# A change to a kernel

A Trainium2 kernel in raw Bass. Each change is traced through the code before it is run; then its result is given, and at the end why.

## The inputs

The reference program's inputs, by name, type and shape:

~~~text
x: float32 [2, 1024, 256]
cond_1024: float32 [2, 256]
L0_cond_weight: float32 [256, 256]
L0_ffn_W_in: float32 [256, 1024]
L0_ffn_b_in: float32 [1024]
L0_ffn_W_out: float32 [1024, 256]
L0_ffn_b_out: float32 [256]
L1_cond_W_f: float32 [256, 256]
L1_cond_b_f: float32 [256]
L1_cond_W_i: float32 [256, 256]
L1_cond_b_i: float32 [256]
L1_cond_W_h: float32 [256, 256]
L1_cond_b_h: float32 [256]
L1_ffn_gate_weight: float32 [8, 256]
L1_ffn_shared_gate_up: float32 [1876, 256]
L1_ffn_shared_down: float32 [256, 938]
L1_ffn_experts_gate_up: float32 [8, 1876, 256]
L1_ffn_experts_down: float32 [8, 256, 938]
~~~

## The kernel

This version passes the check below. Parts that the changes do not touch are left out, as marked.

~~~python
import concourse.bass as bass
from concourse import mybir
from contextlib import ExitStack
F32 = mybir.dt.float32
F16 = mybir.dt.float16
BF16 = mybir.dt.bfloat16
I32 = mybir.dt.int32
U32 = mybir.dt.uint32
ALU = mybir.AluOpType
ACT = mybir.ActivationFunctionType
AX = mybir.AxisListType
ABSMAX = bass.bass_isa.ReduceOp.absmax
P = 128
BATCH, SEQ, D = 2, 1024, 256
TOK = BATCH * SEQ
DC = D // P
FF = 1024
FC = FF // P
E = 8
TOPK = 2
I = 938
IC = -(-I // P)
HALF = I // 2
PAIRS = 2 * DC
DU = IC * D // PAIRS
PAIR = I + DU
SHIFT = PAIR
EW = PAIRS * PAIR
BANK = 512
BLK = 512
NB = TOK // BLK
PAIRS_H = NB * FC // 2
T = TOK // P
JT = TOPK * TOK // P + E
KT = T + JT
RING = 5
ROUTED = (T - 1) // RING
LAST = (KT - 1) // RING
FIRST_LATE = 2
SPLIT_TO = ROUTED + E - FIRST_LATE
assert 1 + ROUTED * RING == T and 1 + LAST * RING == KT
ROW = D + 4
INV, WGT, DST = D, D + 1, D + 2
SLOTS = (JT + 1) * P
OUTR = TOK + P
SHARED_SLOT = E - 1
ROUND = 1.5 * 2.0 ** 23
ROUND256 = ROUND * 256
EPS = 1e-8
TINY = 1e-30
TOP = 2.0 ** 14
STEPS = 4
BESIDE = {10: [(0, 1)], 11: [(0, 2)], 12: [(0, 3)], 13: [(1, 0), (1, 1)], 14: [(1, 2)], 15: [(1, 3)]}
SENDS = {9 + n: range(8 * n, 8 * n + 8) for n in range(4)}
TURN = (6, 7)
LOGITS, CHOOSE, PLACE = 6, 8, 9
LOGIT_BANKS = (2, 1)
def adaln_ffn_moe(nc, x_t, cond_t, cond_w, w_in_t, w_out, bias, rec_w, gate_w, experts, out):
    moved = nc.dram_tensor("moved_rows", (SLOTS, ROW), F32, kind="Internal").ap()
    ctx = ExitStack()
    with ctx:
        def sb(name, shape, dt=F32):
            return ctx.enter_context(nc.sbuf_tensor(name, shape, dt))
        def sem(name):
            return ctx.enter_context(nc.semaphore(name))
        W = sb("weight_slots", [P, SHIFT + E * EW])
        Wh = W[:].bitcast(F16)
        def chunks(ap, c):
            return ap.rearrange("p (c n) -> p c n", c=c)
        def raw(e):
            return e * EW + SHIFT
        NX = DC * TOK
        x0 = chunks(W[:, 0:NX], DC)
        condw = chunks(W[:, NX:NX + DC * D], DC)
        condw_b = W[:, NX + DC * D:NX + 3 * DC * D].rearrange("p (b c n) -> p b c n", b=BATCH, c=DC)
        condw2 = chunks(W[:, NX + 3 * DC * D:NX + 4 * DC * D], DC)
        at = raw(1)
        win_raw = chunks(W[:, at:at + FC * D], FC)
        wout_q = W[:, at:at + FC * D // 2].bitcast(F16).rearrange("p (c n) -> p c n", c=FC)
        at += FC * D
# ... lines 81 to 83 left out
        at = raw(2)
# ... lines 85 to 89 left out
        def hid(b, f):
            g = raw(5) - FC * TOK + (b * FC + f) * BLK
            return W[:, g:g + BLK]
        def hid_pair(m):
            g = raw(5) - FC * TOK + 2 * m * BLK
            return W[:, g:g + 2 * BLK]
        def hid_halves(m):
            g = raw(5) - FC * TOK + 2 * (m - 2) * BLK
            return Wh[:, 2 * g:2 * g + 4 * BLK].rearrange("p (q h n) -> p q h n", q=2, h=2)
        assert raw(5) - FC * TOK - 4 * BLK >= raw(1) + 2 * FC * D
        def gsum(b, c):
            g = at + b * BLK // SEQ * (T // BATCH * ROW) + (b % (SEQ // BLK) * DC + c) * BLK
            return W[:, g:g + BLK]
# ... lines 103 to 106 left out
        rt = chunks(W[:, a5:a5 + 8 * P], 8)
# ... lines 108 to 119 left out
        bia = sb("bia", [P, 16])
# ... lines 121 to 126 left out
        before = sb("before", [P, P], BF16)
# ... lines 128 to 146 left out
        tile_v = sb("tile_v", [1, KT + 1], I32)
# ... lines 148 to 153 left out
        winv = sb("winv", [P, 2, E + 1])
        xin = sb("xin", [P, RING, ROW])
        gup_inv = sb("gup_inv", [P, KT + 1])
        out_wgt = sb("out_wgt", [P, KT + 1])
        y_scale = sb("y_scale", [P, KT])
        dst = sb("dst", [P, KT + 1], I32)
        xT = sb("xT", [P, 2, DC, P], F16)
        work = sb("work", [P, 2 * I])
        silu = work[:, 0:I].rearrange("p (b n) -> p b n", b=2)
        h = work[:, I:2 * I]
        x0_hi = chunks(work[:, 0:DC * BLK], DC)
        x1r = chunks(work[:, 0:4 * D], 4)
        h_inv = sb("h_inv", [P, 3])
        hn = sb("hn", [P, IC * P])
        h_T = sb("h_T", [P, 2, IC, P], F16)
        yb = sb("yb", [P, RING, D])
        idx = sb("idx", [P, RING], U32)
        ps = ctx.enter_context(nc.psum_tensor("ps", [P, 8 * BANK], F32))
        def bank(b, a=0, n=BANK):
            return ps[:, b * BANK + a:b * BANK + a + n]
        def unit_views(slot, p, unit):
            a = slot * EW + (p * PAIR + unit * I)
            n = (I, DU)[unit]
            return W[:, bass.ds(a + SHIFT, n)], Wh[:, bass.ds(a * 2, n)], Wh[:, bass.ds(a * 2 + n, n)]
        ld_cond = sem("ld_cond")
        ld_small = sem("ld_small")
        ld_win = sem("ld_win")
        ld_wout = sem("ld_wout")
        ld_shared = sem("ld_shared")
        consts = sem("consts")
        ident_ok = sem("ident_ok")
        blank_ok = sem("blank_ok")
        blank_out = sem("blank_out")
        dve_step = sem("dve_step")
        pool_step = sem("pool_step")
# ... lines 189 to 234 left out
        logits_kept = sem("logits_kept")
        shifted = sem("shifted")
        exp_done = sem("exp_done")
        chosen_ready = sem("chosen_ready")
        rank_done = sem("rank_done")
# ... lines 240 to 251 left out
        low_done = sem("low_done")
        split_done = sem("split_done")
        xT_raw = sem("xT_raw")
        xT_ready = sem("xT_ready")
        meta_ready = sem("meta_ready")
        g_done = sem("g_done")
        u_done = sem("u_done")
        silu_ready = sem("silu_ready")
        h_ready = sem("h_ready")
        h_step = sem("h_step")
        yscale_ready = sem("yscale_ready")
        hn_ready = sem("hn_ready")
        t_done = sem("t_done")
        hT_high = sem("hT_high")
        hT_low = sem("hT_low")
        d_done = sem("d_done")
        y_ready = sem("y_ready")
        idx_ready = sem("idx_ready")
        add_turn = sem("add_turn")
        added = sem("added")
        ld_x = [sem(f"ld_x{b}") for b in range(NB)]
        stored = [sem(f"stored{u}") for u in range(4)]
        xin_ready = [sem(f"xin_ready{u}") for u in range(RING)]
        ld_exp = [sem(f"ld_exp{e}") for e in range(ROUTED)]
        ld_late = sem("ld_late")
        block = ctx.enter_context(nc.Block())
        @block.sync
        def _(sp):
            sp.dma_start(cond[:], cond_t).then_inc(ld_cond, 16)
            sp.dma_start(condw, cond_w).then_inc(ld_cond, 16)
            for b in range(NB):
                t = slice(b * BLK, (b + 1) * BLK)
                sp.dma_start(x1[:, :, t], x_t[:, :, t]).then_inc(ld_x[b], 16)
            sp.dma_start(win_raw, w_in_t).then_inc(ld_win, 16)
            sp.dma_start(bia[:], bias).then_inc(ld_small, 16)
            sp.dma_start(wout, w_out).then_inc(ld_wout, 16)
            sp.dma_start(recw, rec_w).then_inc(ld_small, 16)
            sp.dma_start(gatew[:], gate_w).then_inc(ld_small, 16)
            sp.dma_start(W[:, raw(SHARED_SLOT):raw(SHARED_SLOT) + EW], experts[E]).then_inc(ld_shared, 16)
            sp.wait_ge(blank_ok, 1)
            sp.dma_start(moved.rearrange("(j p) n -> p j n", p=P),
                         blank.unsqueeze(1).to_broadcast([P, JT + 1, ROW])).then_inc(blank_out, 16)
            def load_expert(e):
                sp.dma_start(W[:, raw(e):raw(e) + EW], experts[e]).then_inc(ld_exp[e], 16)
            sp.wait_ge(xq_ready, NB)
            sp.wait_ge(xs_mm, NB * DC)
            load_expert(0)
            sp.wait_ge(mm2_done, NB * DC)
# ... lines 300 to 303 left out
            def load_x(j, u):
                sp.dma_start(xin[:, u, :], moved[bass.ds(j * P, P), :]).then_inc(xin_ready[u], 16)
            def load_late(e):
                if e > FIRST_LATE:
                    sp.wait_ge(ld_late, 16 * (e - FIRST_LATE))
                sp.dma_start(W[:, raw(e):raw(e) + EW], experts[e]).then_inc(ld_late, 16)
            sp.wait_ge(hid_ready, BATCH * DC)
            load_late(2)
# ... lines 312 to 338 left out
            load_x(JT, 0)
            sp.wait_ge(xin_ready[0], 16 * (JT // RING + 1))
            sp.wait_ge(added, 16 * (KT + 2))
        @block.gpsimd
        def _(pool):
            G = nc.gpsimd
# ... lines 345 to 353 left out
            G.memset(hn[:, I:IC * P], 0.0).then_inc(consts, 1)
            G.memset(tile_v[0:1, 0:T], 0).then_inc(consts, 1)
            G.memset(tile_at[0:1, 0:T], 2 * SHARED_SLOT * EW).then_inc(consts, 1)
            pool.wait_ge(pool_step, 5)
            G.affine_select(out=ident[:], in_=ident[:], compare_op=ALU.not_equal, fill=1.0, base=0,
# ... lines 359 to 364 left out
            G.tensor_copy(iota_f[:], iota_i[:]).then_inc(consts, 1)
            pool.wait_ge(ident_ok, 1)
            G.tensor_copy(ident_h[:], ident[:]).then_inc(consts, 1)
            pool.wait_ge(blank_ok, 1)
            for q in range(2):
                G.dma_start(out[TOK + q * 64:TOK + q * 64 + 64, :], blank[q * 64:q * 64 + 64, 0:D])\
                    .then_inc(added, 16)
            pool.wait_ge(xmax_part, 1)
            G.partition_all_reduce(amax[:, 9:10], amax[:, 8:9], P, ABSMAX).then_inc(xmax_all, 1)
            pool.wait_ge(ld_small, 16 * 3)
            pool.wait_ge(xs_mm, NB * DC)
            for c in range(DC):
                G.tensor_scalar(x1[:, c, :], x1[:, c, :], b_out[:, c:c + 1], 1.0, ALU.add, ALU.mult)\
                    .then_inc(xb_ready, 1)
            pool.wait_ge(wstat_ready, 1)
            pool.wait_ge(wint_done, 2 * DC)
            for f in range(FC):
                G.tensor_scalar(wout[:, f, :], wout[:, f, :], wstat[:, 6, f:f + 1], ROUND, ALU.mult, ALU.add)\
                    .then_inc(wq_step, 1)
            pool.wait_ge(wq_step, FC)
            G.tensor_scalar(wout, wout, ROUND + 127.0, ROUND - 128.0, ALU.min, ALU.max).then_inc(wq_step, 1)
            pool.wait_ge(wq_step, FC + 1)
            G.tensor_scalar(wout_q, wout, -ROUND, 1.0, ALU.add, ALU.mult).then_inc(woutq_ready, 1)
            pool.wait_ge(wtop_part, 1)
            G.partition_all_reduce(wtop[:, 1:2], wtop[:, 0:1], P, ABSMAX).then_inc(wtop_all, 1)
            def full_max(v):
                pool.wait_ge(wmax_part, v + 1)
                pool.sem_inc(max_turn, 1)
                G.partition_all_reduce(all_max[:], own_max[:], P, ABSMAX).then_inc(wmax_all, 1)
# ... lines 394 to 397 left out
            for n in range(NB * FC):
                pool.wait_ge(hclamp, n // 2 + 1)
                G.tensor_scalar(hid(*divmod(n, FC)), hid(*divmod(n, FC)), -ROUND, wsf[:, n % FC:n % FC + 1],
                                ALU.add, ALU.mult).then_inc(hscaled, 1)
            pool.wait_ge(wscale_ready, 1)
# ... lines 403 to 416 left out
            def add(i, u):
                G.tensor_copy(idx[:, u:u + 1].bitcast(I32), dst[:, bass.ds(i, 1)]).then_inc(idx_ready, 1)
                pool.wait_ge(y_ready, i + 1)
                pool.wait_ge(added, (i + 2) * 16)
                pool.wait_ge(idx_ready, i + 1)
                pool.sem_inc(add_turn, 1)
                G.indirect_dma_start(out, bass.IndirectOffsetOnAxis(ap=idx[:, u:u + 1], axis=0), yb[:, u, :],
                                     None, compute_op=ALU.add).then_inc(added, 16)
# ... lines 425 to 454 left out
        def _(act):
            A = nc.scalar.activation
# ... lines 457 to 474 left out
            for b in range(NB):
                t = slice(b * BLK, (b + 1) * BLK)
                A(x0[:, :, t], x0[:, :, t], ACT.Identity, bias=big[:, 0:1], scale=sc[:, 2:3]).then_inc(xround, 1)
            for g in range(NB * FC):
                b, f = divmod(g, FC)
# ... lines 480 to 483 left out
            for m in range(PAIRS_H + 2):
                if m < PAIRS_H:
                    A(hid_pair(m), hid_pair(m), ACT.Identity, bias=big[:, 0:1], scale=sc[:, 4:5]).then_inc(hround, 1)
                if m >= 2:
                    act.wait_ge(hscaled, 2 * (m - 1))
# ... lines 489 to 492 left out
            def gates(n):
                b, c = divmod(n, DC)
                t = slice(b * BLK, (b + 1) * BLK)
                act.wait_ge(rec_done, n + 1)
                a = 3 * (n % 2)
                A(fgate[:, c, t], bank(a), ACT.Sigmoid, bias=b_rec[:, 0, c:c + 1])
                A(igate[:, c, t], bank(a + 1), ACT.Sigmoid, bias=b_rec[:, 1, c:c + 1])
                A(cand[:, c, t], bank(a + 2), ACT.Identity, bias=b_rec[:, 2, c:c + 1]).then_inc(gates_done, 1)
            for n in range(NB * DC):
                gates(n)
# ... lines 503 to 507 left out
            def drain_rows(t0):
                for t in range(t0, t0 + 4):
                    act.wait_ge(rowt_done, t0 + 4)
                    if t >= 4:
                        act.wait_ge(rows_ready, t - 3)
                    A(hrow[:, t % 4, :], bank(t // 2 % 2, t % 2 * D, D), ACT.Copy).then_inc(rows_raw, 1)
            drain_rows(0)
            drain_rows(4)
            gate_ps = ps[:, 0:2 * BANK].rearrange("p (b n) -> p b n", b=2)[:, :, 0:HALF]
            def silu_of(k, first=False):
                act.wait_ge(g_done, k + 1)
                act.wait_ge(meta_ready, k + 1)
                if not first:
                    act.wait_ge(h_ready, k)
                A(silu, gate_ps, ACT.Silu, scale=gup_inv[:, bass.ds(k, 1)]).then_inc(silu_ready, 1)
            def drain_y(i, u):
                act.wait_ge(d_done, i + 1)
                act.wait_ge(yscale_ready, i + 1)
                A(yb[:, u, :], bank(6, 0, D), ACT.Copy, scale=y_scale[:, bass.ds(i, 1)]).then_inc(y_ready, 1)
            def drain_x(k):
                act.wait_ge(xT_raw, k + 1)
                A(xT[:].rearrange("p s c t -> p (s c t)"), bank(7, 0, D).bitcast(F16), ACT.Copy).then_inc(xT_ready, 1)
            def high_h(k):
                act.wait_ge(t_done, k + 1)
                A(h_T[:, 0].rearrange("p c t -> p (c t)"), ps[:, 4 * BANK:6 * BANK], ACT.Copy).then_inc(hT_high, 1)
            def norm_h(k):
                act.wait_ge(h_step, k * 3 + 3)
                A(hn[:, 0:I], h, ACT.Copy, scale=h_inv[:, 2:3]).then_inc(hn_ready, 1)
            def high_halves(e, step):
                v = e + 1
                act.wait_ge(wscale_ready, v + 1)
                for p in range(2 * step - 4, 2 * step - 2):
                    for unit in range(2):
                        src, hi, _ = unit_views(e, p, unit)
                        act.wait_ge(low_done, v * (2 * PAIRS) + (2 * p + unit + 1))
                        A(hi, src, ACT.Copy, scale=wscale[:, unit:unit + 1]).then_inc(high_done, 1)
            drain_x(0)
            for u in range(4):
                act.wait_ge(stored[u], 16 * T // 4)
            for k in range(T):
                silu_of(k, k == 0)
                if k in TURN:
                    drain_rows(T // 2 + 4 * TURN.index(k))
                drain_x(k + 1)
                if k >= 2:
                    if k >= 2 + RING:
                        act.wait_ge(added, (k + 1 - RING) * 16 + 16)
                    drain_y(k - 2, (k - 2) % RING)
                if k >= 1:
                    high_h(k - 1)
                if k == 0:
                    act.wait_ge(consts, 11)
                norm_h(k)
                if k == CHOOSE:
                    act.wait_ge(shifted, 1)
                    A(rt[:, 1, :], rt[:, 0, :], ACT.Exp).then_inc(exp_done, 1)
                for e, step in BESIDE.get(k, ()):
                    if step >= 2:
                        high_halves(e, step)
            for steps, splits in (((ROUTED, SPLIT_TO), True), ((SPLIT_TO, LAST), False)):
                with act.Fori(*steps) as q:
                    for u in range(RING):
                        k = q * RING + (u + 1)
                        silu_of(k)
                        drain_x(q * RING + (u + 2))
                        act.wait_ge(added, (q * RING + (u + 3 - RING)) * 16)
                        drain_y(q * RING + (u - 1), (u - 1) % RING)
                        high_h(q * RING + u)
                        norm_h(k)
                        if splits and u in (2, 3):
                            high_halves(q - (ROUTED - FIRST_LATE), u)
            act.wait_ge(added, 16 * (KT - RING + 1))
            drain_y(KT - 2, (KT - 2) % RING)
            high_h(KT - 1)
            act.wait_ge(added, 16 * (KT - RING + 2))
            drain_y(KT - 1, (KT - 1) % RING)
        @block.vector
        def _(dve):
            steps = [0]
            def then(ins):
                steps[0] += 1
                ins.then_inc(dve_step, 1)
                dve.wait_ge(dve_step, steps[0])
            V = nc.vector
# ... lines 592 to 601 left out
            def weight_scale(w, a):
                then(V.tensor_reduce(wstat[:, a, :], w, AX.X, ALU.max, apply_absolute_value=True))
                then(V.tensor_scalar(wstat[:, a, :], wstat[:, a, :], EPS, None, ALU.max))
                then(V.reciprocal(wstat[:, a + 1, :], wstat[:, a, :]))
                V.tensor_scalar(wstat[:, a + 2, :], wstat[:, a + 1, :], 127.0, None, ALU.mult)
                return V.tensor_scalar(wstat[:, a + 3, :], wstat[:, a, :], 1.0 / 127.0, None, ALU.mult)
# ... lines 608 to 616 left out
            for b in range(NB):
                for c in range(DC):
# ... lines 619 to 622 left out
                    if n == 2:
                        dve.wait_ge(ld_wout, 16)
                        weight_scale(wout, 4).then_inc(wstat_ready, 1)
                        dve.wait_ge(wstat_ready, 1)
                        V.tensor_reduce(wtop[:, 0:1], wstat[:, 7, :], AX.X, ALU.max).then_inc(wtop_part, 1)
            then(ins)
            V.tensor_reduce(amax[:, 8:9], amax[:, 0:8], AX.X, ALU.max).then_inc(xmax_part, 1)
            dve.wait_ge(xmax_all, 1)
            then(V.tensor_scalar(sc[:, 0:1], amax[:, 9:10], EPS, None, ALU.max))
# ... lines 632 to 635 left out
            for b in range(NB):
                t = slice(b * BLK, (b + 1) * BLK)
                dve.wait_ge(xround, b + 1)
                then(V.tensor_scalar(x0[:, :, t], x0[:, :, t], ROUND - 32768.0, ROUND + 32767.0, ALU.max, ALU.min))
                then(V.tensor_scalar(x0_hi, x0[:, :, t], ROUND, ROUND256, ALU.subtract, ALU.add))
                then(V.tensor_scalar(xq[:, 0, :, t], x0_hi, ROUND256, None, ALU.subtract))
                V.scalar_tensor_tensor(xq[:, 1, :, t], x0[:, :, t], ROUND, xq[:, 0, :, t], ALU.subtract,
                                       ALU.subtract).then_inc(xq_ready, 1)
            def maxima(slot, half):
                pairs = W[:, bass.ds(raw(slot) + half * 2 * PAIR, 2 * PAIR)].rearrange("p (q n) -> p q n", q=2)
                V.tensor_reduce(part_max[:, 0, half:half + 1], pairs[:, :, 0:I], AX.XY, ALU.max,
                                apply_absolute_value=True)
                V.tensor_reduce(part_max[:, 1, half:half + 1], pairs[:, :, I:PAIR], AX.XY, ALU.max,
                                apply_absolute_value=True).then_inc(max_step, 1)
            def own_maximum(v):
                dve.wait_ge(max_step, v * 2 + 2)
                V.tensor_reduce(own_max[:], part_max[:], AX.X, ALU.max).then_inc(wmax_part, 1)
            def weight_scales(v):
                dve.wait_ge(wmax_all, v + 1)
                col = bass.ds(v, 1)
                V.tensor_scalar(winv[:, :, col], all_max[:].unsqueeze(2), TINY, 1.0 / TOP, ALU.max, ALU.mult)
                V.tensor_scalar(winv_now[:], all_max[:], TINY, 1.0 / TOP, ALU.max, ALU.mult).then_inc(winv_ready, 1)
                dve.wait_ge(winv_ready, v + 1)
                V.reciprocal(wscale[:], winv_now[:]).then_inc(wscale_ready, 1)
                dve.wait_ge(wscale_ready, v + 1)
            for n in range(NB * FC):
                b, f = divmod(n, FC)
                dve.wait_ge(gelu_done, n + 1)
                if n in (20, 26):
                    dve.wait_ge(ld_shared, 16)
                    maxima(SHARED_SLOT, int(n == 26))
                if n == 27:
                    own_maximum(0)
                if n == 30:
                    weight_scales(0)
                ins = V.tensor_reduce(amax[:, 10 + n:11 + n], hid(b, f), AX.X, ALU.max,
                                      apply_absolute_value=True)
            then(ins)
            V.tensor_reduce(amax[:, 42:43], amax[:, 10:42], AX.X, ALU.max).then_inc(hmax_part, 1)
            dve.wait_ge(hmax_all, 1)
            then(V.tensor_scalar(sc[:, 5:6], amax[:, 43:44], EPS, None, ALU.max))
            then(V.reciprocal(sc[:, 6:7], sc[:, 5:6]))
            V.tensor_scalar(sc[:, 7:8], sc[:, 5:6], 1.0 / 32767.0, None, ALU.mult)
# ... lines 679 to 684 left out
            def split_hidden(m):
                if m < PAIRS_H:
                    dve.wait_ge(hround, m + 1)
                    V.tensor_scalar(hid_pair(m), hid_pair(m), ROUND + 32767.0, ROUND - 32768.0, ALU.min, ALU.max)\
                        .then_inc(hclamp, 1)
                if m >= 2:
                    dve.wait_ge(hhigh, m - 1)
                    halves = hid_halves(m - 2)
                    V.tensor_tensor(halves[:, :, 1, :], hid_pair(m - 2).rearrange("p (q n) -> p q n", q=2),
                                    halves[:, :, 0, :], ALU.subtract).then_inc(hq_ready, 1)
            def drain_x1(b):
                dve.wait_ge(xb_ready, DC)
                for c in range(DC):
                    g = DC * b + c
                    t = slice(b * BLK, (b + 1) * BLK)
                    dve.wait_ge(mm2_done, g + 1)
                    V.scalar_tensor_tensor(x1[:, c, t], bank(g), wtop[:, 3:4], x1[:, c, t], ALU.mult, ALU.add)\
                        .then_inc(x1_ready, 1)
            def low_halves(slot, v, pairs):
                for p in pairs:
                    for unit in range(2):
                        src, hi, lo = unit_views(slot, p, unit)
                        dve.wait_ge(high_done, v * (2 * PAIRS) + (2 * p + unit + 1))
                        V.scalar_tensor_tensor(lo, src, wscale[:, unit:unit + 1], hi, ALU.mult, ALU.subtract)\
                            .then_inc(low_done, 1)
                if p == PAIRS - 1:
                    dve.wait_ge(low_done, v * (2 * PAIRS) + (2 * PAIRS + 2))
                    dve.sem_inc(split_done, 1)
            def weight_step(e, step):
                if step < 2:
                    maxima(e, step)
                    if step == 1:
                        own_maximum(e + 1)
                else:
                    low_halves(e, e + 1, range(2 * step - 4, 2 * step - 2))
# ... lines 720 to 728 left out
            def gate_sum(b, c):
                t = slice(b * BLK, (b + 1) * BLK)
                n = DC * b + c + 1
                dve.wait_ge(gates_done, n)
                then(V.scalar_tensor_tensor(gsum(b, c), fgate[:, c, t], EPS, igate[:, c, t], ALU.add, ALU.add))
                V.reciprocal(gsum(b, c), gsum(b, c)).then_inc(inv_ready, 1)
            def recur(bb, c):
                t = slice(bb * SEQ, (bb + 1) * SEQ)
                dve.wait_ge(decay_ready, DC * (bb + 1) * (SEQ // BLK))
                f = fgate[:, c, t]
                V.tensor_tensor_scan(hT[:, c, t], f, f, cond[:, c, bb:bb + 1], ALU.mult, ALU.bypass)
                dve.wait_ge(info_ready, DC * (bb + 1) * (SEQ // BLK))
                suffix = cand[:, c, t]
                then(V.tensor_tensor_scan(suffix[:, ::-1], f[:, ::-1], f[:, ::-1], 1.0, ALU.mult, ALU.bypass))
                i = igate[:, c, t]
                then(V.tensor_tensor(i, i, suffix, ALU.mult))
                then(V.tensor_tensor_scan(suffix, i, i, 0.0, ALU.add, ALU.bypass))
                V.tensor_tensor(hT[:, c, t], hT[:, c, t], suffix, ALU.add).then_inc(hid_ready, 1)
# ... lines 747 to 763 left out
            def keep_logits(half):
                dve.wait_ge(logits_done, half + 1)
                V.tensor_copy(rt[:, 7, half * P // 2:(half + 1) * P // 2], bank(LOGIT_BANKS[half], 0, P // 2)).then_inc(logits_kept, 1)
                dve.wait_ge(logits_kept, half + 1)
            def take_shared_meta(k):
                dve.wait_ge(rows_ready, k + 1)
                V.tensor_tensor(gup_inv[:, k:k + 1], rows[:, k, INV:INV + 1], winv[:, 0, 0:1], ALU.mult)
                V.tensor_copy(out_wgt[:, k:k + 1], winv[:, 1, 0:1])
                V.tensor_copy(dst[:, k:k + 1], rowid[:, k:k + 1]).then_inc(meta_ready, 1)
# ... lines 773 to 785 left out
            def te(i):
                return rt[:, i, :].rearrange("p (t e) -> p t e", e=E)
            def per_tile(i):
                return r1[:, i, :].unsqueeze(2).to_broadcast([P, T, E])
            def choose():
                logits = te(7)
                then(V.tensor_reduce(r1[:, 0, :], logits, AX.X, ALU.max))
                V.tensor_tensor(te(0), logits, per_tile(0), ALU.subtract).then_inc(shifted, 1)
                dve.wait_ge(exp_done, 1)
                then(V.tensor_reduce(r1[:, 1, :], te(1), AX.X, ALU.add))
                then(V.reciprocal(r1[:, 2, :], r1[:, 1, :]))
# ... lines 797 to 815 left out
            def keep_ranks():
                dve.wait_ge(rank_done, 1)
                V.tensor_copy(te(7), bank(0, 0, P).rearrange("p (t e) -> p t e", e=E))
                V.tensor_copy(rt[:, 5, :].rearrange("p (e t) -> p e t", e=E),
                              bank(0, P, P).rearrange("p (t e) -> p e t", e=E)).then_inc(ranks_kept, 1)
                dve.wait_ge(ranks_kept, 1)
            def place():
# ... lines 823 to 827 left out
                then(V.tensor_scalar(r8[:, 1, :], r8[:, 0, :], ROUND, ROUND, ALU.add, ALU.subtract))
                then(V.tensor_scalar(r8[:, 2, :], r8[:, 1, :], 1.0, None, ALU.max))
                then(V.tensor_tensor_scan(r8[:, 3, :], r8[:, 2, :], r8[:, 2, :], 0.0, ALU.add, ALU.bypass))
                then(V.tensor_tensor(r8[:, 4, :], r8[:, 3, :], r8[:, 2, :], ALU.subtract))
                then(V.tensor_scalar(r8[:, 5, :], r8[:, 4, :], float(P), None, ALU.mult))
                then(V.tensor_tensor(rt[:, 5, :], rt[:, 6, :], rt[:, 5, :], ALU.subtract))
                then(V.tensor_tensor(te(7), te(7), et.rearrange("p e t -> p t e"), ALU.add))
                then(V.tensor_tensor(te(7), te(7), r8[:, 5, :].unsqueeze(1).to_broadcast([P, T, E]), ALU.add))
                for k in range(TOPK):
                    then(V.tensor_tensor(te(3 + k), te(3 + k), te(7), ALU.mult))
                    then(V.tensor_reduce(topf[:, k, :], te(3 + k), AX.X, ALU.add))
                V.tensor_copy(slot_of[:], topf[:])
                V.tensor_copy(rows[:, :, WGT:WGT + 1], r1[:, 6, :].unsqueeze(2)).then_inc(route_ready, 1)
                then(V.tensor_tensor(owner_f, r8[0:1, 3, :].unsqueeze(1).to_broadcast([1, JT + 1, E]),
                                     iota_f[0:1, :].unsqueeze(2).to_broadcast([1, JT + 1, E]), ALU.is_le))
                then(V.tensor_reduce(owner_r[:], owner_f, AX.X, ALU.add))
                then(V.tensor_scalar(owner_r[:], owner_r[:], E - 1.0, None, ALU.min))
                V.tensor_scalar(tile_v[0:1, T:KT + 1], owner_r[:], 1.0, None, ALU.add)
                V.tensor_scalar(tile_at[0:1, T:KT + 1], owner_r[:], 2.0 * EW, None, ALU.mult).then_inc(owner_ready, 1)
            up_ps = ps[:, 2 * BANK:4 * BANK].rearrange("p (b n) -> p b n", b=2)[:, :, 0:HALF]
            def times_up(k, first=False):
                dve.wait_ge(u_done, k + 1)
                dve.wait_ge(silu_ready, k + 1)
                if not first:
                    dve.wait_ge(hn_ready, k)
                V.tensor_tensor(h.rearrange("p (b n) -> p b n", b=2), silu, up_ps, ALU.mult).then_inc(h_ready, 1)
                dve.wait_ge(h_ready, k + 1)
                V.tensor_reduce(h_inv[:, 0:1], h, AX.X, ALU.max, apply_absolute_value=True).then_inc(h_step, 1)
                dve.wait_ge(h_step, k * 3 + 1)
                V.tensor_scalar(h_inv[:, 1:2], h_inv[:, 0:1], TINY, 1.0 / TOP, ALU.max, ALU.mult).then_inc(h_step, 1)
                dve.wait_ge(h_step, k * 3 + 2)
                V.reciprocal(h_inv[:, 2:3], h_inv[:, 1:2]).then_inc(h_step, 1)
                one = bass.ds(k, 1)
                V.scalar_tensor_tensor(y_scale[:, one], h_inv[:, 1:2], gup_inv[:, one], out_wgt[:, one], ALU.mult,
                                       ALU.mult).then_inc(yscale_ready, 1)
            def take_meta(k, u, loaded, v):
                dve.wait_ge(*loaded)
                one = bass.ds(k, 1)
                V.tensor_tensor(gup_inv[:, one], xin[:, u, INV:INV + 1], winv[:, 0, bass.ds(v, 1)], ALU.mult)
                V.tensor_tensor(out_wgt[:, one], xin[:, u, WGT:WGT + 1], winv[:, 1, bass.ds(v, 1)], ALU.mult)
                V.tensor_copy(dst[:, one], xin[:, u, DST:DST + 1].bitcast(I32)).then_inc(meta_ready, 1)
            def low_h(k):
                dve.wait_ge(hT_high, k + 1)
                V.tensor_tensor(h_T[:, 1].rearrange("p c t -> p (c t)"), ps[:, 4 * BANK:6 * BANK],
                                h_T[:, 0].rearrange("p c t -> p (c t)"), ALU.subtract).then_inc(hT_low, 1)
            def scales_of(k):
                return dve.value_load(tile_v[0:1, bass.ds(k, 1)], min_val=0, max_val=E)
            for k in range(T):
                times_up(k, k == 0)
# ... lines 877 to 880 left out
                else:
                    take_meta(T, 0, (xin_ready[0], 16), scales_of(T))
                if k < 4:
                    gate_sum(2 + k // 2, k % 2)
                elif k < 6:
                    recur(1, k - 4)
                if k in TURN:
                    make_rows(T // 2 + 4 * TURN.index(k))
                if k == CHOOSE:
                    choose()
                beside = BESIDE.get(k, ())
                for e, step in beside:
                    if step < 2:
                        if step == 0:
                            dve.wait_ge(ld_exp[e], 16)
                        weight_step(e, step)
                    if step == 2:
                        weight_scales(e + 1)
                if k >= 1:
                    low_h(k - 1)
                if k == PLACE:
                    keep_ranks()
                    place()
                for e, step in beside:
                    if step >= 2:
                        weight_step(e, step)
            for steps_, splits in (((ROUTED, SPLIT_TO), True), ((SPLIT_TO, LAST), False)):
                with dve.Fori(*steps_) as q:
                    for u in range(RING):
                        k = q * RING + (u + 1)
                        times_up(k)
                        i = q * RING + (u + 2)
                        more, v = divmod(u + 1, RING)
                        take_meta(i, v, (xin_ready[v], (q + (more + 1 - ROUTED)) * 16), scales_of(i))
                        e = q - (ROUTED - FIRST_LATE)
                        if splits and u < 2:
                            if u == 0:
                                dve.wait_ge(ld_late, (q - (ROUTED - 1)) * 16)
                            weight_step(e, u)
                        if splits and u == 2:
                            weight_scales(q + (FIRST_LATE - ROUTED + 1))
                        low_h(q * RING + u)
                        if splits and u in (2, 3):
                            weight_step(e, u)
            low_h(KT - 1)
        @block.tensor
        def _(pe):
            M = nc.tensor.matmul
            pe.wait_ge(condw_ready, BATCH * DC)
            n = 0
            for b in range(NB):
# ... lines 932 to 980 left out
                                    start=(f == 0 and not low), stop=(f == FC - 1 and low == 1))
                        if f == FC - 1:
                            ins.then_inc(mm2_done, 1)
            def turn_rows(t0):
                for t in range(t0, t0 + 4):
                    for c in range(DC):
                        ins = nc.tensor.transpose(bank(t // 2 % 2, (t % 2 * DC + c) * P, P),
                                                  hT[:, c, t * P:(t + 1) * P], ident[:])
                    ins.then_inc(rowt_done, 1)
            pe.wait_ge(ld_small, 16 * 3)
            for n in range(NB * DC):
                if n == NB * DC - 1:
                    pe.wait_ge(gates_done, n)
                    pe.wait_ge(hid_ready, DC)
                    turn_rows(0)
                b, o = divmod(n, DC)
                a = 3 * (n % 2)
                pe.wait_ge(x1_ready, max(DC * (b + 1), a + 3))
                if n >= 2:
                    pe.wait_ge(gates_done, n - 1)
# ... lines 1001 to 1012 left out
            def logits(half):
                for t in range(half * T // 2, (half + 1) * T // 2):
                    for c in range(DC):
                        ins = M(bank(LOGIT_BANKS[half], t % (T // 2) * E, E), hT[:, c, t * P:(t + 1) * P], gatew[:, c, :],
                                start=(c == 0), stop=(c == DC - 1))
                ins.then_inc(logits_done, 1)
# ... lines 1019 to 1021 left out
            pe.wait_ge(gates_done, NB * DC)
            def turn_x(row, loaded):
                pe.wait_ge(*loaded)
                halves = row[:, 0:D].bitcast(F16)
                to = bank(7, 0, D).bitcast(F16)
                for q in range(2 * DC):
                    ins = nc.tensor.transpose(to[:, q * P:(q + 1) * P], halves[:, q * P:(q + 1) * P], ident_h[:])
                ins.then_inc(xT_raw, 1)
            def product(which, at):
                for c in range(DC):
                    a = 2 * PAIR * (2 * c + which)
                    for part, low in ((0, 0), (0, 1), (1, 0)):
                        for b in range(2):
                            ins = M(bank(2 * which + b, 0, HALF), xT[:, part, c, :],
                                    Wh[:, bass.ds(at + (a + low * I + b * HALF), HALF)],
                                    start=(c == 0 and part == 0 and low == 0), stop=(c == DC - 1 and part == 1))
                return ins
            def gate_up(k, at, first=False):
                pe.wait_ge(xT_ready, k + 1)
                if not first:
                    pe.wait_ge(silu_ready, k)
                product(0, at).then_inc(g_done, 1)
                if not first:
                    pe.wait_ge(h_ready, k)
                product(1, at).then_inc(u_done, 1)
            def down(i, at, first=False):
                pe.wait_ge(hT_low, i + 1)
                if not first:
                    pe.wait_ge(y_ready, i)
                for c in range(IC):
                    a = 2 * (c // 2 * PAIR + I) + c % 2 * D
                    for part, low in ((0, 0), (0, 1), (1, 0)):
                        ins = M(bank(6, 0, D), h_T[:, part, c, :], Wh[:, bass.ds(at + (a + low * DU), D)],
                                start=(c == 0 and part == 0 and low == 0), stop=(c == IC - 1 and part == 1))
                ins.then_inc(d_done, 1)
            def turn_h(i, first=False):
                pe.wait_ge(hn_ready, i + 1)
                if not first:
                    pe.wait_ge(hT_low, i)
                for c in range(IC):
                    ins = nc.tensor.transpose(bank(4, c * P, P), hn[:, c * P:(c + 1) * P], ident[:])
                ins.then_inc(t_done, 1)
            def weights_of(k):
                v = pe.value_load(tile_v[0:1, bass.ds(k, 1)], min_val=0, max_val=E)
                pe.wait_ge(split_done, v + 1)
                return place_of(k)
            def place_of(k):
                return pe.value_load(tile_at[0:1, bass.ds(k, 1)], min_val=0, max_val=2 * SHARED_SLOT * EW)
            shared = 2 * SHARED_SLOT * EW
            pe.wait_ge(consts, 11)
            turn_x(rows[:, 0, :], (rows_ready, 1))
            pe.wait_ge(split_done, 1)
            pe.wait_ge(rows_raw, 8)
            pe.wait_ge(logits_kept, 1)
            for k in range(T):
                if k - 1 in TURN:
                    pe.wait_ge(rows_raw, T // 2 + 4 * (TURN.index(k - 1) + 1))
                if k - 1 == LOGITS:
                    pe.wait_ge(logits_kept, 2)
                if k - 1 == PLACE:
                    pe.wait_ge(ranks_kept, 1)
                gate_up(k, shared, k == 0)
                if k in TURN:
                    pe.wait_ge(silu_ready, k + 1)
                    pe.wait_ge(hid_ready, BATCH * DC)
                    turn_rows(T // 2 + 4 * TURN.index(k))
                if k == LOGITS:
                    pe.wait_ge(rows_raw, 12)
                    logits(1)
                if k + 1 < T:
                    turn_x(rows[:, k + 1, :], (rows_ready, k + 2))
                else:
                    turn_x(xin[:, 0, :], (xin_ready[0], 16))
                if k >= 2:
                    down(k - 2, shared, k == 2)
                if k >= 1:
                    turn_h(k - 1, k == 1)
                if k == PLACE:
                    pe.wait_ge(silu_ready, k + 1)
                    pe.wait_ge(chosen_ready, 1)
                    flat = chosen[:].rearrange("p t e -> p (t e)")
                    M(bank(0, 0, P), before[:], flat, start=True, stop=True)
                    M(bank(0, P, P), ones[:], flat, start=True, stop=True).then_inc(rank_done, 1)
            pe.wait_ge(owner_ready, 1)
            with pe.Fori(ROUTED, LAST) as q:
                for u in range(RING):
                    k = q * RING + (u + 1)
                    gate_up(k, weights_of(k))
                    more, v = divmod(u + 1, RING)
                    turn_x(xin[:, v, :], (xin_ready[v], (q + (more + 1 - ROUTED)) * 16))
                    down(q * RING + (u - 1), place_of(q * RING + (u - 1)))
                    turn_h(q * RING + u)
            down(KT - 2, place_of(KT - 2))
            turn_h(KT - 1)
            down(KT - 1, place_of(KT - 1))
def kernel(**inputs):
    import numpy as np
    import concourse.bacc as bacc
    from concourse.bass_utils import run_bass_kernel_spmd as run
    def part(a, c):
        return np.ascontiguousarray(a.reshape(c, P, -1).transpose(1, 0, 2))
    n = {k: np.asarray(v) for k, v in inputs.items()}
    def expert(gate_up, down):
        gu = part(gate_up.T, DC).reshape(P, PAIRS, I)
        dn = part(np.pad(down.T, ((0, IC * P - I), (0, 0))), IC).reshape(P, PAIRS, DU)
        return np.concatenate([gu, dn], 2).reshape(P, EW)
    all_experts = [expert(n["L1_ffn_experts_gate_up"][e], n["L1_ffn_experts_down"][e]) for e in range(E)]
    all_experts.append(expert(n["L1_ffn_shared_gate_up"], n["L1_ffn_shared_down"]))
    bias = [part(n["L0_ffn_b_in"][:, None], FC)[:, :, 0], part(n["L0_ffn_b_out"][:, None], DC)[:, :, 0]]
    bias += [part(n[f"L1_cond_b_{g}"][:, None], DC)[:, :, 0] for g in "fih"]
    arrays = {
        "x_t": part(n["x"].reshape(TOK, D).T, DC),
# ... lines 1134 to 1136 left out
        "w_out": part(n["L0_ffn_W_out"], FC),
        "bias": np.concatenate(bias, 1),
        "rec_w": np.ascontiguousarray(np.stack([part(n[f"L1_cond_W_{g}"].T, DC) for g in "fih"], 1)),
        "gate_w": part(n["L1_ffn_gate_weight"].T, DC),
# ... lines 1141 to 1143 left out
    args = [nc.dram_tensor(f"in_{k}", a.shape, F32, kind="ExternalInput").ap() for k, a in arrays.items()]
    out = nc.dram_tensor("out_rows", (OUTR, D), F32, kind="ExternalOutput").ap()
# ... lines 1146 to 1149 left out
~~~

## The check

Each version is built for the chip and then run in the instruction-level simulator with its race detector on. The run must end, and the outputs must be finite and agree with the reference within bounds. A version can fail by a data race, a semaphore race, a deadlock, NaN or inf, wrong values, a read of memory that it has not written, or a refusal by the build. The simulator fills memory that was never written with NaN and refuses most reads of bytes that still belong to an earlier tile.

## Change 1, to the kernel above

~~~diff
--- before.py
+++ after.py
@@ -49,6 +49,7 @@
 EPS = 1e-8
 TINY = 1e-30
 TOP = 2.0 ** 14
+TOP_SUM = 2.0 ** 15
 STEPS = 4
 BESIDE = {10: [(0, 1)], 11: [(0, 2)], 12: [(0, 3)], 13: [(1, 0), (1, 1)], 14: [(1, 2)], 15: [(1, 3)]}
 SENDS = {9 + n: range(8 * n, 8 * n + 8) for n in range(4)}
@@ -176,6 +177,7 @@
             n = (I, DU)[unit]
             return W[:, bass.ds(a + SHIFT, n)], Wh[:, bass.ds(a * 2, n)], Wh[:, bass.ds(a * 2 + n, n)]
         ld_cond = sem("ld_cond")
+        ld_bias = sem("ld_bias")
         ld_small = sem("ld_small")
         ld_win = sem("ld_win")
         ld_wout = sem("ld_wout")
@@ -258,6 +260,7 @@
         u_done = sem("u_done")
         silu_ready = sem("silu_ready")
         h_ready = sem("h_ready")
+        h_summed = sem("h_summed")
         h_step = sem("h_step")
         yscale_ready = sem("yscale_ready")
         hn_ready = sem("hn_ready")
@@ -283,11 +286,11 @@
                 t = slice(b * BLK, (b + 1) * BLK)
                 sp.dma_start(x1[:, :, t], x_t[:, :, t]).then_inc(ld_x[b], 16)
             sp.dma_start(win_raw, w_in_t).then_inc(ld_win, 16)
-            sp.dma_start(bia[:], bias).then_inc(ld_small, 16)
+            sp.dma_start(bia[:], bias).then_inc(ld_bias, 16)
             sp.dma_start(wout, w_out).then_inc(ld_wout, 16)
+            sp.dma_start(W[:, raw(SHARED_SLOT):raw(SHARED_SLOT) + EW], experts[E]).then_inc(ld_shared, 16)
             sp.dma_start(recw, rec_w).then_inc(ld_small, 16)
             sp.dma_start(gatew[:], gate_w).then_inc(ld_small, 16)
-            sp.dma_start(W[:, raw(SHARED_SLOT):raw(SHARED_SLOT) + EW], experts[E]).then_inc(ld_shared, 16)
             sp.wait_ge(blank_ok, 1)
             sp.dma_start(moved.rearrange("(j p) n -> p j n", p=P),
                          blank.unsqueeze(1).to_broadcast([P, JT + 1, ROW])).then_inc(blank_out, 16)
@@ -371,7 +374,7 @@
                     .then_inc(added, 16)
             pool.wait_ge(xmax_part, 1)
             G.partition_all_reduce(amax[:, 9:10], amax[:, 8:9], P, ABSMAX).then_inc(xmax_all, 1)
-            pool.wait_ge(ld_small, 16 * 3)
+            pool.wait_ge(ld_bias, 16)
             pool.wait_ge(xs_mm, NB * DC)
             for c in range(DC):
                 G.tensor_scalar(x1[:, c, :], x1[:, c, :], b_out[:, c:c + 1], 1.0, ALU.add, ALU.mult)\
@@ -520,6 +523,9 @@
                 if not first:
                     act.wait_ge(h_ready, k)
                 A(silu, gate_ps, ACT.Silu, scale=gup_inv[:, bass.ds(k, 1)]).then_inc(silu_ready, 1)
+            def sum_h(k):
+                act.wait_ge(h_ready, k + 1)
+                A(work[:, 0:I], h, ACT.Abs, accum_out=h_inv[:, 0:1]).then_inc(h_summed, 1)
             def drain_y(i, u):
                 act.wait_ge(d_done, i + 1)
                 act.wait_ge(yscale_ready, i + 1)
@@ -531,7 +537,7 @@
                 act.wait_ge(t_done, k + 1)
                 A(h_T[:, 0].rearrange("p c t -> p (c t)"), ps[:, 4 * BANK:6 * BANK], ACT.Copy).then_inc(hT_high, 1)
             def norm_h(k):
-                act.wait_ge(h_step, k * 3 + 3)
+                act.wait_ge(h_step, k * 2 + 2)
                 A(hn[:, 0:I], h, ACT.Copy, scale=h_inv[:, 2:3]).then_inc(hn_ready, 1)
             def high_halves(e, step):
                 v = e + 1
@@ -549,6 +555,7 @@
                 if k in TURN:
                     drain_rows(T // 2 + 4 * TURN.index(k))
                 drain_x(k + 1)
+                sum_h(k)
                 if k >= 2:
                     if k >= 2 + RING:
                         act.wait_ge(added, (k + 1 - RING) * 16 + 16)
@@ -570,6 +577,7 @@
                         k = q * RING + (u + 1)
                         silu_of(k)
                         drain_x(q * RING + (u + 2))
+                        sum_h(k)
                         act.wait_ge(added, (q * RING + (u + 3 - RING)) * 16)
                         drain_y(q * RING + (u - 1), (u - 1) % RING)
                         high_h(q * RING + u)
@@ -661,12 +669,12 @@
             for n in range(NB * FC):
                 b, f = divmod(n, FC)
                 dve.wait_ge(gelu_done, n + 1)
-                if n in (20, 26):
+                if n in (6, 12):
                     dve.wait_ge(ld_shared, 16)
-                    maxima(SHARED_SLOT, int(n == 26))
-                if n == 27:
+                    maxima(SHARED_SLOT, int(n == 12))
+                if n == 13:
                     own_maximum(0)
-                if n == 30:
+                if n == 20:
                     weight_scales(0)
                 ins = V.tensor_reduce(amax[:, 10 + n:11 + n], hid(b, f), AX.X, ALU.max,
                                       apply_absolute_value=True)
@@ -851,11 +859,11 @@
                 if not first:
                     dve.wait_ge(hn_ready, k)
                 V.tensor_tensor(h.rearrange("p (b n) -> p b n", b=2), silu, up_ps, ALU.mult).then_inc(h_ready, 1)
-                dve.wait_ge(h_ready, k + 1)
-                V.tensor_reduce(h_inv[:, 0:1], h, AX.X, ALU.max, apply_absolute_value=True).then_inc(h_step, 1)
-                dve.wait_ge(h_step, k * 3 + 1)
-                V.tensor_scalar(h_inv[:, 1:2], h_inv[:, 0:1], TINY, 1.0 / TOP, ALU.max, ALU.mult).then_inc(h_step, 1)
-                dve.wait_ge(h_step, k * 3 + 2)
+            def h_scales(k):
+                dve.wait_ge(h_summed, k + 1)
+                V.tensor_scalar(h_inv[:, 1:2], h_inv[:, 0:1], TINY, 1.0 / TOP_SUM, ALU.max, ALU.mult)\
+                    .then_inc(h_step, 1)
+                dve.wait_ge(h_step, k * 2 + 1)
                 V.reciprocal(h_inv[:, 2:3], h_inv[:, 1:2]).then_inc(h_step, 1)
                 one = bass.ds(k, 1)
                 V.scalar_tensor_tensor(y_scale[:, one], h_inv[:, 1:2], gup_inv[:, one], out_wgt[:, one], ALU.mult,
@@ -896,6 +904,7 @@
                         weight_step(e, step)
                     if step == 2:
                         weight_scales(e + 1)
+                h_scales(k)
                 if k >= 1:
                     low_h(k - 1)
                 if k == PLACE:
@@ -919,6 +928,7 @@
                             weight_step(e, u)
                         if splits and u == 2:
                             weight_scales(q + (FIRST_LATE - ROUTED + 1))
+                        h_scales(k)
                         low_h(q * RING + u)
                         if splits and u in (2, 3):
                             weight_step(e, u)
@@ -987,7 +997,7 @@
                         ins = nc.tensor.transpose(bank(t // 2 % 2, (t % 2 * DC + c) * P, P),
                                                   hT[:, c, t * P:(t + 1) * P], ident[:])
                     ins.then_inc(rowt_done, 1)
-            pe.wait_ge(ld_small, 16 * 3)
+            pe.wait_ge(ld_small, 16 * 2)
             for n in range(NB * DC):
                 if n == NB * DC - 1:
                     pe.wait_ge(gates_done, n)
@@ -1036,11 +1046,12 @@
                                     Wh[:, bass.ds(at + (a + low * I + b * HALF), HALF)],
                                     start=(c == 0 and part == 0 and low == 0), stop=(c == DC - 1 and part == 1))
                 return ins
-            def gate_up(k, at, first=False):
+            def gate(k, at, first=False):
                 pe.wait_ge(xT_ready, k + 1)
                 if not first:
                     pe.wait_ge(silu_ready, k)
                 product(0, at).then_inc(g_done, 1)
+            def up(k, at, first=False):
                 if not first:
                     pe.wait_ge(h_ready, k)
                 product(1, at).then_inc(u_done, 1)
@@ -1061,10 +1072,8 @@
                 for c in range(IC):
                     ins = nc.tensor.transpose(bank(4, c * P, P), hn[:, c * P:(c + 1) * P], ident[:])
                 ins.then_inc(t_done, 1)
-            def weights_of(k):
-                v = pe.value_load(tile_v[0:1, bass.ds(k, 1)], min_val=0, max_val=E)
-                pe.wait_ge(split_done, v + 1)
-                return place_of(k)
+            def owner_of(k):
+                return pe.value_load(tile_v[0:1, bass.ds(k, 1)], min_val=0, max_val=E)
             def place_of(k):
                 return pe.value_load(tile_at[0:1, bass.ds(k, 1)], min_val=0, max_val=2 * SHARED_SLOT * EW)
             shared = 2 * SHARED_SLOT * EW
@@ -1080,7 +1089,8 @@
                     pe.wait_ge(logits_kept, 2)
                 if k - 1 == PLACE:
                     pe.wait_ge(ranks_kept, 1)
-                gate_up(k, shared, k == 0)
+                gate(k, shared, k == 0)
+                up(k, shared, k == 0)
                 if k in TURN:
                     pe.wait_ge(silu_ready, k + 1)
                     pe.wait_ge(hid_ready, BATCH * DC)
@@ -1106,10 +1116,18 @@
             with pe.Fori(ROUTED, LAST) as q:
                 for u in range(RING):
                     k = q * RING + (u + 1)
-                    gate_up(k, weights_of(k))
-                    more, v = divmod(u + 1, RING)
-                    turn_x(xin[:, v, :], (xin_ready[v], (q + (more + 1 - ROUTED)) * 16))
-                    down(q * RING + (u - 1), place_of(q * RING + (u - 1)))
+                    if u == 0:
+                        v, at = owner_of(k), {0: place_of(k)}
+                    pe.wait_ge(split_done, v + 1)
+                    gate(k, at[u])
+                    if u < 2:
+                        at[u - 2] = place_of(q * RING + (u - 1))
+                    if u < RING - 1:
+                        v, at[u + 1] = owner_of(q * RING + (u + 2)), place_of(q * RING + (u + 2))
+                    up(k, at[u])
+                    more, w = divmod(u + 1, RING)
+                    turn_x(xin[:, w, :], (xin_ready[w], (q + (more + 1 - ROUTED)) * 16))
+                    down(q * RING + (u - 1), at[u - 2])
                     turn_h(q * RING + u)
             down(KT - 2, place_of(KT - 2))
             turn_h(KT - 1)
~~~

### Trace

**Step 1. The diff in order.**
- `TOP_SUM = 2^15`: a new constant.
- `ld_bias`, `h_summed`: new semaphores.
- SP: `bia` now increments `ld_bias`, and the `ld_shared` load moves ahead of `recw` and `gatew`.
- Pool: the wait before the `b_out` add becomes `ld_bias >= 16`.
- ACT: new `sum_h(k)` reads `h`, writes `work[:, 0:I]` and `h_inv[:, 0:1]`, and increments `h_summed`. `norm_h` waits for `h_step >= 2k+2`. `sum_h(k)` follows `drain_x` in both loops.
- DVE: shared-expert maxima move to n = 6 and 12, `own_maximum(0)` to 13, `weight_scales(0)` to 20.
- DVE: `times_up` ends after `h_ready`. The rest moves to `h_scales(k)`, placed before `low_h` in both loops, with two `h_step` increments per trip.
- PE: the `ld_small` wait drops to 32; `gate_up` is split into `gate` and `up`; `weights_of` becomes `owner_of` plus a dictionary `at`.

**Step 2. Loads.** `ld_small` now gets 16 from `recw` and 16 from `gatew`, 32 in total, and PE waits for 32. `ld_bias` reaches 16 and Pool waits for that. `b_rec` in `gates` is covered: Pool's `ld_bias` wait precedes `xb_ready`, DVE waits `xb_ready` before `x1_ready`, PE waits `x1_ready`, and ACT waits `rec_done`. The ACT wait covering the GELU's `b_in` bias lies in omitted lines, so it stays unjudged. No wait on SP stands ahead of the moved shared load, and DVE still waits for `ld_shared >= 16` at n = 6.

**Step 3. Scale arithmetic.** Do fp16 halves overflow with a sum instead of a maximum? `h_inv[:, 1:2] = max(sum, 1e-30)/32768`, and the reciprocal multiplies `h`. Since |h| ≤ sum, |hn| ≤ 32768, below fp16's 65504. A zero row gives 1e-30/32768 ≈ 3e-35, a normal fp32 whose reciprocal is about 3.3e34, and 0 times that is 0. `y_scale` uses the same `h_inv[:, 1:2]`, so the factor cancels. For equal magnitudes the scaled entries are about 35, still well above fp16's small end, so the low half keeps its bits. The values hold.

**Step 4. `sum_h` as an instruction and as a writer.** ACT takes SBUF operands and can give an accumulator output; the Trainium skill lists abs as a filler in every table set. Its scratch output overwrites `silu`. Is DVE still reading it? `act.wait_ge(h_ready, k + 1)` follows the `tensor_tensor` that reads `silu`, so that read is over. Does `silu_of(k+1)` overlap the scratch write? Between them ACT executes `norm_h(k)`, whose `h_step >= 2k+2` follows DVE's `h_summed >= k+1` wait, hence completion of `sum_h(k)`. `h_inv[:, 0:1]` is rewritten at k+1 only after that same wait, past DVE's read. `h_inv[:, 2:3]` is rewritten after `times_up(k)` has waited `hn_ready >= k`. These accesses are ordered.

**Step 5. First trips of the static loop.** k = 0: PE issues `gate(0)`, `up(0)`, then `turn_x` of row 1. ACT: `silu_of(0)`, `drain_x(1)`, `sum_h(0)` waiting `h_ready >= 1`. DVE: `times_up(0)` gives `h_ready` 1, metadata and `gate_sum` follow, then `h_scales(0)` waits `h_summed >= 1` and raises `h_step` to 2. ACT's `norm_h(0)` waits for exactly 2. At k = 1, `high_h(0)` precedes `norm_h(1)` on ACT and `h_scales(1)` precedes `low_h(0)` on DVE; `high_h(0)` needs only PE's `t_done`, which needs `hn_ready` 1. That trip runs. After k = 7, `h_step` is 16.

**Step 6. Trip k = 8, `CHOOSE`.** `h_scales` moved the `h_step` increments later in DVE's trip. Does anything DVE executes between `times_up(8)` and `h_scales(8)` need ACT to be past `norm_h(8)`? DVE's order in the trip is `times_up(k)`, metadata, `if k == CHOOSE: choose()`, the `beside` work, `h_scales(k)`. Inside `choose`, printed lines give `.then_inc(shifted, 1)` and then `dve.wait_ge(exp_done, 1)`.

The only printed increment of `exp_done` is ACT's `A(rt[:, 1, :], rt[:, 0, :], ACT.Exp).then_inc(exp_done, 1)`, under `if k == CHOOSE`, after `norm_h(k)`. ACT's order at k = 8 is `silu_of(8)`, `drain_x(9)`, `sum_h(8)`, `drain_y(6)`, `high_h(7)`, `norm_h(8)`, Exp. `norm_h(8)` waits for `h_step >= 18`.

`h_step` stands at 16. Values 17 and 18 come only from `h_scales(8)`, which DVE reaches after `choose()` returns. DVE therefore waits for `exp_done`, ACT for `h_step` 18, and neither queue skips ahead: the Trainium skill states that ScalarE and VectorE queues are strict FIFO.

**Step 7. Could an earlier count break the cycle?** `exp_done` starts at 0, and the omitted tail of `choose` comes after the wait on the same DVE stream, so it cannot release it. `h_step` increments twice per `h_scales`; eight trips give 16, never 18. In the old order, `times_up(8)` delivered all three increments, to 27, before `choose`, and `norm_h(8)` waited for 8·3+3 = 27; that release is what the split removed. The cycle is unconditional and independent of timing.

**Step 8. Remaining places.** At u = 0 on PE, `at` holds 0, then -2 and 1; u = 1 sets -1 and 2; u = 2 reads `at[0]` for `down`, the tile of u = 0; u = 4 reads `at[2]`. The indices are right. `v` is loaded one trip early and awaited before its own `gate`; the old inner `v` became `w`, so nothing is clobbered. In ACT's dynamic loop, `sum_h(k)` precedes `norm_h(k)`, and DVE's earlier work there (`take_meta`, `weight_step`) has no printed wait on a post-`norm_h` ACT instruction of the same trip. The earlier shared maxima at n = 6 to 20 rest partly on omitted Pool lines before `full_max(0)`.

**Step 9. Weighing.** Scales, scratch reuse, PE addresses and load counts close. The trip k = 8 has a two-engine cycle: DVE in `choose` on `exp_done`, ACT in `norm_h(8)` on `h_step` 18. It is met on every schedule before any routed tile, so the forecast is a deadlock.

Verdict before the run: it deadlocks (chance of passing: 3 in 100).

### Result

The version deadlocked.

~~~text
DeadlockException: Deadlock detected!
simulate(): machine quiescent with 20 timeline(s) still parked — deadlock:
  core 0 I-108: parked on SemWait { wait: SyncWait { sync_type: semaphore, id: 166, ant_name: Some("sent"), wait_mode: sem_ge_imm, wait_value: Some(512), wait_reg: None }, receive_overhead_ns: 0 }
  core 0 I-1281: parked on SemWait { wait: SyncWait { sync_type: semaphore, id: 185, ant_name: Some("h_step"), wait_mode: sem_ge_imm, wait_value: Some(18), wait_reg: None }, receive_overhead_ns: 8 }
  core 0 I-2516: parked on SemWait { wait: SyncWait { sync_type: semaphore, id: 160, ant_name: Some("exp_done"), wait_mode: sem_ge_imm, wait_value: Some(1), wait_reg: None }, receive_overhead_ns: 7 }
[cut]
~~~

## Trying a fix

Steps 6 and 7 hold: I-1281 is `norm_h(8)`, awaiting `h_step` 18; I-2516 is `choose`, awaiting `exp_done` 1. ACT must issue Exp before `norm_h(8)`, which keeps `h_scales` late. Other printed waits show no such cycle. I-108's `sent` 512 likely follows; the message is cut.

~~~diff
--- before.py
+++ after.py
@@ -565,8 +565,8 @@
                 if k == 0:
                     act.wait_ge(consts, 11)
-                norm_h(k)
                 if k == CHOOSE:
                     act.wait_ge(shifted, 1)
                     A(rt[:, 1, :], rt[:, 0, :], ACT.Exp).then_inc(exp_done, 1)
+                norm_h(k)
                 for e, step in BESIDE.get(k, ()):
                     if step >= 2:
~~~

DVE raises `shifted` without needing `norm_h(8)`, so Exp can release `choose`; `h_scales(8)` then raises `h_step` to 18 for `norm_h(8)`. `shifted` and `exp_done` still order the accesses to `rt`. The risk is a second fault in the later trips that the run never reached: the left-out Pool and SP waits, or the PE addresses in the dynamic loop. The printed orders there close, so a pass is likely. Chance of passing: 85 in 100.

The patched version passed the check.

The pass confirms the cure: the cycle is gone and the change is kept whole. The patched version was not run on a chip. `norm_h(8)` now also stands behind the wait for `shifted`; that orders nothing more, since `h_step` 18 already comes after `choose()` on DVE. The try's "ACT must issue Exp before `norm_h(8)`" is too strong: by the printed code, calling `h_scales(8)` before `choose()` would also break the cycle. Its "likely" on `sent` is a guess at left-out lines.

## Why change 1 failed

Two engines that run their queues in order deadlock when each waits for an increment that stands behind the other's wait. The rule follows from the in-order queues that the trace cites. Before the change, all of `times_up(8)`'s `h_step` increments came ahead of `choose()`, so the same `choose()` and Exp lines were safe.

A chip would hang too: the Trainium skill on hangs names an unsatisfiable set of semaphore waits as a cause. The chip was not run.

The trace in hindsight. The forecast was right, and by the real cause. Step 6 decided it by setting the order of DVE against that of ACT, and step 7 closed the way out by count. Both hold.

Steps 2 and 8 stayed open on left-out lines: the ACT wait covering the `b_in` bias, and the Pool work before `full_max(0)`. The patched version passed with those lines unchanged, which settles them for the simulator. Step 8 slips on one point that changes nothing: at `u = 0`, `v` is loaded in its own trip, not one trip early.

To carry over. When increments move to a later place in one engine's stream, list every wait on another engine that stands between the old and new places, and check that the engine serving it does not first wait, directly or through another engine, for the moved increments.
